# A change to a kernel

A Trainium2 kernel in raw Bass for eight cores. Each change is traced through the code before it is run; then its result is given, and at the end why.

## The inputs

From the reference program:

~~~python
kernel_name = 'mk_adaln_d1_jaxref_r8_8dbf39'
~~~

The reference program's inputs, by name, type and shape, before any split over the cores:

~~~text
L0_attn_x: float32 [8, 512, 128]
L0_attn_in_proj_w: float32 [256, 128]
L0_attn_in_proj_b: float32 [256]
L0_attn_conv_w: float32 [128, 1, 4]
L0_attn_conv_b: float32 [128]
L0_attn_A_log: float32 [128, 32]
L0_attn_B_w: float32 [32, 128]
L0_attn_B_b: float32 [32]
L0_attn_C_w: float32 [32, 128]
L0_attn_C_b: float32 [32]
L0_attn_dt_w: float32 [128, 128]
L0_attn_dt_b: float32 [128]
L0_attn_out_w: float32 [128, 128]
L0_attn_out_b: float32 [128]
L0_attn_ln_g: float32 [128]
L0_attn_ln_beta: float32 [128]
L0_ffn_Wg: float32 [128, 16]
L0_ffn_W1: float32 [16, 128, 256]
L0_ffn_b1: float32 [16, 256]
L0_ffn_W11: float32 [16, 128, 256]
L0_ffn_b11: float32 [16, 256]
L0_ffn_W2: float32 [16, 256, 128]
L0_ffn_b2: float32 [16, 128]
L0_ffn_Ws1: float32 [128, 512]
L0_ffn_bs1: float32 [512]
L0_ffn_Ws11: float32 [128, 512]
L0_ffn_bs11: float32 [512]
L0_ffn_Ws2: float32 [512, 128]
L0_ffn_bs2: float32 [128]
L0_c: float32 [8, 128]
L0_wmod: float32 [128, 768]
~~~

## The kernel

This version passes the check below. Parts that the changes do not touch are left out, as marked.

~~~python
from contextlib import ExitStack
import numpy as np
import concourse.bass as bass
from concourse import mybir
F32 = mybir.dt.float32
F32R = mybir.dt.float32r
ALU = mybir.AluOpType
ACT = mybir.ActivationFunctionType
AX = mybir.AxisListType
CORES = 8
T, D, N = 512, 128, 32
E, H, HS = 16, 256, 512
P = 128
TT = T // P
NB = 2
TB = T // NB
# ... lines 17 to 22 stand in the diff
UNITS = TILES // G
SHARED = HS // H
NE = SHARED + E
MH = H // P
WE = 2 * H + MH * D + 2 * MH
XPAD, KW = 2, 4
EPS = 1e-5
EULER = 2.718281828459045
LIMIT = 10.0
HUGE = 3e38
CONST = dict(ct=P, cols=16, ident=P, win=2 * D, wdt=D, wb=P, wc=P, alog_d=N, restart=TB, wout=D, wg=E,
             lng=D, lnb=D, order=E, ysel=2 * N - DL, sel=N, alog_t=TILES)
IN_B, CONV_W, CONV_B, B_B, C_B, DT_B, OUT_B, BS2 = 0, 2, 6, 7, 8, 9, 10, 11
SIZES = [6, 7, 7, 6, 6]
FIRST = [sum(SIZES[:i]) for i in range(len(SIZES))]
NG = len(SIZES)
GM = max(SIZES)
STEPS = NB * NG
NU = STEPS * KC
HALF = NU // NB
SEG = 2 * CHUNK + 1
BRING = CRING = 3
IRING = 2
# ... lines 46 to 49 left out
AHEAD = 3
# ... lines 51 to 53 left out
class Chain:
    def __init__(self, eng, sem):
        self.eng, self.sem, self.n = eng, sem, 0
    def __call__(self, ins):
        ins.then_inc(self.sem, 1)
        self.n += 1
    def wait(self, but=0):
        self.eng.wait_ge(self.sem, self.n - but)
def schedule():
    def share(n, k):
        return range(-(-n * k // KC), -(-n * (k + 1) // KC))
    def sums(u):
        step, k = divmod(u, KC)
        if k < 2 and (step == 0 or step % NG == 0):
            return [("ysum", (step - 1, range(SIZES[-1]), 3, 4))] if step and k == 0 else []
        of = step - 1 if k < 2 else step
        n = SIZES[of % NG]
        out = [("ysum", (of, range(n // 2) if k % 2 == 0 else range(n // 2, n), 2 - k // 2 * 2, 4 - k // 2 * 2))]
        return out + [("ysum", (of, range(n), 2, 3))] * (k == 3 and step % NG == NG - 1)
    def unit(u, beside=(), experts=None, late=(), before_d=(), last=False):
        step, k = divmod(u, KC)
# ... lines 75 to 91 stand in the diff
        if u >= HALF:
            out += list(before_d) + [("d", u)]
        ahead = u + (2 if u < HALF - 1 else 1)
        if ahead < NU and u != HALF - 2:
            out += [("exp", ahead)]
# ... lines 97 to 103 left out
        if k == KC - 1:
            out += [("load_c", step + CRING - 1)] * (CRING <= step + CRING - 1 < STEPS)
        if step + 1 < STEPS:
            n = SIZES[(step + 1) % NG]
            out += [("inv", (step + 1, j))
                    for j in (share(n, k) if step else range(AHEAD + (n - AHEAD) * max(k - 1, 0) // (KC - 1) * (k > 0),
# ... lines 110 to 116 stand in the diff
    def h1(x):
        return [("h1", x), ("act1", x)]
    def q(x):
        return [("q", x), ("gate", x)]
    def second_half(x):
        out = [("h11", x + 1)] * (NE + 1 < x + 1 < NB * NE) + [("hid", x)]
        if x + 2 < NB * NE:
            out += h1(x + 2)
        e = x - NE
        out += [("gate_t", 1)] * (e == 4) + [("b2", 1)] * (e == 5)
# ... lines 127 to 137 stand in the diff
            w += 1
        items += unit(u, beside)
    first = [([("seeds", 1)], [("gate_y", 0), ("mid0", 0)]),
             ([("warm", 6), ("mid1", 0)], [("mid2", 0), ("warm", 6), ("norm2", 0)]),
# ... lines 142 to 144 left out
    for u in range(HALF, NU):
# ... lines 146 to 150 left out
        else:
            beside = list(weights)
# ... lines 153 to 163 left out
    after = {NE + 1: [("mid5", 1)], NE + 2: [("fin", 0)], NB * NE - 1: [("rest", 1), ("last", 1)]}
# ... lines 165 to 167 left out
def build(nc, x, consts, wmod, wexp, b2, out):
    items = schedule()
    with ExitStack() as ctx:
        def sb(name, cols, dt=F32, parts=P):
# ... lines 172 to 182 left out
        def cst(name):
            a, z = at[name]
            return cs[:, a:z]
        def col(i, rows=slice(0, P)):
            return cs[rows, at["cols"][0] + i:at["cols"][0] + i + 1]
        wmod_sb, b2_sb = sb("wmod_sb", 6 * D), sb("b2_sb", D, F32, E)
        Wall = sb("WE", NE * WE)
        W = [Wall[:, k * WE:(k + 1) * WE] for k in range(NE)]
        bias_sb = sb("bias_sb", NE * 2 * MH)
        bcols = [sb(f"bcols{i}", KB) for i in range(2)]
        brows = [sb(f"brows{i}", P, F32R) for i in range(2)]
        bsel = sb("bsel", NBIAS, F32R)
        X, sct = sb("X", T), sb("sct", P)
# ... lines 196 to 202 left out
        XC = sb("XC", T + KW - 1)
        XS, ZG = sb("XS", T), sb("ZG", T)
        DT, C0, CC, U = sb("DT", T), sb("C0", T), sb("CC", T), sb("U", T)
        kap = sb("kap", NB * KC)
        bcb = sb("bcb", 1)
        BC = sb("BC", T, F32, 2 * N)
# ... lines 209 to 211 left out
        DD = [sb(f"DD{i}", GM * SEG) for i in range(2)]
        yg = sb("yg", TB)
        om, X2n = sb("om", TB), sb("X2n", TB)
# ... lines 215 to 229 left out
        with ExitStack() as ring:
            def rows_of(name, count):
                return [ring.enter_context(nc.sbuf_tensor(f"{name}{i}", [P, GM * TB], F32)) for i in range(count)]
            Bt, Ct, IV = rows_of("Bt", BRING), rows_of("Ct", CRING), rows_of("IV", IRING)
# ... lines 234 to 236 left out
        EB = [bank(f"e_{i}", 2) for i in range(2)]
        YSA = bank("y_sum")
        F0 = bank("f0")
        F12 = bank("f12", 2)
# ... lines 241 to 249 stand in the diff
        LG_PS = [F[2], EB[0][:, 512:1024]]
        GT_PS = [F[1], EB[1][:, 0:512]]
        WARM_PS = F[2][:, 0:TB]
        YACC = [YSA[:, TB:2 * TB], EB[1][:, 512:512 + TB]]
# ... lines 254 to 256 left out
        def eb_before(u):
            return u - (3 if u < HALF else 2)
        def h1_bank(x):
            return F[x % 2][:, :]
# ... lines 261 to 269 stand in the diff
            o_ps x2_ready xn2_ready h2T_ps h2T_ready lg_ps lg_read lgd_ready ex_ready gt_ready gT_ps gT_ready gd_stored
            h1_ps h11_ps a1_ready sg_ready acc_done b2_ps shared_done q_done hid_done second_done out_ready stored order_ready
            bcols_ready bsel_ready brows_ps bhi_ready brows_ready
            bias_in gab_in modb_ready pool_own b0_ps ub0_done h2H_ready h2L_ready hi_ready lo_ready lod_ready""".split()
        sems = {n: sem(n) for n in names}
        b_loaded = [sem(f"b_loaded{i}") for i in range(BRING)]
        w_loaded = [sem(f"w_loaded{e}") for e in range(NE)]
        c_loaded = [sem(f"c_loaded{i}") for i in range(CRING)]
        g_loaded = [sem(f"g_loaded{i}") for i in range(GRING)]
        bc_stored = [sem(f"bc_stored{i}") for i in range(NB)]
        def s(name):
            return sems[name]
        def blk(t, b):
            return t[:, b * TB:(b + 1) * TB]
        def tiles(ap, w=D):
            return ap.rearrange("p (j d) -> p j d", d=w)
        def where(u):
            step, k = divmod(u, KC)
            b, g = divmod(step, NG)
            return step, k, b, FIRST[g], SIZES[g]
        def inverses_before(step):
            return sum(SIZES[j % NG] for j in range(step))
# ... lines 292 to 297 stand in the diff
        def gate_row(eng, x):
            n = x - SHARED
            eng.wait_ge(s("sg_ready"), n - GRING + 1)
            eng.dma_start(gate_tile(n), GD[n:n + 1, :].broadcast_to([P, TB])
# ... lines 302 to 304 left out
        def _(sp):
            def consts_in(a, z, done):
                sp.dma_start(cs[:, a:z], consts[:, a:z]).then_inc(s(done), 16)
            sp.dma_start(X[:, :], x).then_inc(s("ld_x"), 16)
            consts_in(at["ident"][0], at["wdt"][0], "ld_id")
            sp.wait_ge(s("ld_x"), 16)
# ... lines 311 to 332 stand in the diff
                if what == "load_b":
                    sp.wait_ge(s("d_done"), KC * (i - BRING + 1))
                    rows(i, 0, Bt[i % BRING]).then_inc(b_loaded[i % BRING], 16)
                elif what == "load_c":
                    sp.wait_ge(s("ysum_done"), i - CRING + 1)
                    rows(i, N, Ct[i % CRING]).then_inc(c_loaded[i % CRING], 16)
# ... lines 339 to 347 left out
                elif what in ("fin", "last"):
                    sp.wait_ge(s("out_ready"), i + 1)
                    sp.dma_start(blk(out, i), blk(X2, i)).then_inc(s("stored"), 16)
            sp.wait_ge(s("stored"), 16 * NB)
        @block.gpsimd
        def _(pool):
            gp = nc.gpsimd
            own = Chain(pool, s("pool_own"))
            gp.memset(mexp[:, :], -0.5).then_inc(s("mexp_set"), 1)
            gp.memset(XC[:, :], 0.0).then_inc(s("xc_set"), 1)
            for t in bcols:
                gp.memset(t[:, :], 0.0).then_inc(s("bcols_ready"), 1)
            for t in DD:
                gp.memset(t[:, :], 0.0).then_inc(s("d_set"), 1)
            pool.wait_ge(s("d_set"), 2)
            for t in DD:
                gp.memset(segs(t, GM)[:, :, 0:1], HUGE).then_inc(s("d_set"), 1)
            pool.wait_ge(s("mexp_set"), 1)
            own(gp.memset(euler[:, :], EULER))
            def inv_std(n, w):
                pool.wait_ge(s("var_ready"), n + 1)
                gp.tensor_tensor(rstd[:, 0:w], ve[:, 0:w], mexp[:, 0:w], ALU.pow).then_inc(s("rstd_ready"), 1)
            inv_std(0, TT)
            pool.wait_ge(s("ld_id"), 16)
            gp.tensor_copy(y_order[:, :].rearrange("p (g u l) -> p g u l", g=G, l=DL),
                           cst("ident").rearrange("p (u g l) -> p g u l", g=G, l=DL)).then_inc(s("order_ready"), 1)
            pool.wait_ge(s("ld_c2"), 32)
            gp.tensor_scalar(experts[:, :], cst("order"), -1.0, float(E), ALU.mult, ALU.add).then_inc(s("experts_set"), 1)
# ... lines 376 to 384 stand in the diff
                    gp.tensor_tensor(r, r, u.unsqueeze(1).broadcast_to([P, n, CHUNK]), ALU.mult
                                     ).then_inc(s("ub_done"), 1)
                    if i == 14:
                        own.wait()
                        gp.tensor_tensor(tiles(XG[:, :]), tiles(X[:, :]), gbias[:, :].unsqueeze(1).broadcast_to([P, TT, D]),
                                         ALU.add).then_inc(s("xg_done"), 1)
# ... lines 391 to 413 stand in the diff
                                     ).then_inc(s("kap_ready"), 1)
                elif what == "u":
                    own(gp.tensor_scalar(blk(DT, i), blk(DT, i), -1.0 / LIMIT, None, ALU.mult))
                    own.wait()
                    gp.tensor_tensor(blk(U, i), blk(DT, i), blk(XS, i), ALU.mult).then_inc(s("u_ready"), 1)
                elif what == "guards":
                    pool.wait_ge(s("gab_in"), 2)
                    pool.wait_ge(s("ld_c2"), 32)
                    own(gp.tensor_scalar(sgn[:, :], gab[:, :], 0.0, 2.0, ALU.is_ge, ALU.mult))
                    own(gp.tensor_scalar(mag[:, :], mag[:, :], 0.25, None, ALU.max))
                    own.wait()
                    own(gp.tensor_scalar(sgn[:, :], sgn[:, :], -1.0, None, ALU.add))
                    own.wait()
                    own(gp.tensor_tensor(gab[:, :], sgn[:, :], mag[:, :], ALU.mult))
                    own.wait()
# ... lines 429 to 448 left out
                        gp.tensor_tensor(shift[:, :], shift[:, :], rstd[:, 0:BT], ALU.mult).then_inc(s("shift_ready"), 1)
# ... lines 450 to 466 left out
        def _(pe):
            mm, tr = nc.tensor.matmul, nc.tensor.transpose
            ident = cst("ident")
            pe.wait_ge(s("sct_ready"), 1)
            pe.wait_ge(s("ld_m1"), 16)
# ... lines 472 to 474 left out
            pe.wait_ge(s("ld_id"), 16)
            for j in range(TT):
                pe.wait_ge(s("xn_ready"), j + 1)
                tr(HT_PS[:, j * P:(j + 1) * P], Xn[:, j * P:(j + 1) * P], ident).then_inc(s("hT_ps"), 1)
            for n, r in enumerate(XC_PARTS):
                pe.wait_ge(s("hT_ready"), n + 1)
# ... lines 481 to 516 stand in the diff
                b, e = divmod(x, NE)
                to = [dst[:, m * TB:(m + 1) * TB] for m in range(MH)]
                if b == 0:
# ... lines 520 to 548 left out
            def second(x):
# ... lines 550 to 563 left out
                for m in range(MH):
                    for j in range(BT):
                        last = mm(to[:, j * D:(j + 1) * D], HID[x % 2][:, m * TB + j * P:m * TB + (j + 1) * P],
                                  W[e][:, 2 * H + m * D:2 * H + (m + 1) * D], start=alone and m == 0 and j == 0,
                                  stop=(alone or e == NE - 1) and m == MH - 1, skip_group_check=True)
                last.then_inc(s("second_done"), 1)
            for what, i in items:
                if what == "ysum":
# ... lines 572 to 585 stand in the diff
                    else:
                        pe.wait_ge(s("prod_done"), NU - 1)
                    for j in range(BT):
                        cols = slice(j * P, (j + 1) * P)
                        mm(O_PS[i][:, cols], blk(hbT, i)[:, cols], ident, start=j == 0, stop=False, skip_group_check=True)
                elif what == "mid0":
                    pe.wait_ge(s("yg_done"), i + 1)
                    if i == 0:
                        pe.wait_ge(s("ld_c2"), 32)
                    for j in range(BT):
                        cols = slice(j * P, (j + 1) * P)
                        last = mm(O_PS[i][:, cols], yg[:, cols], cst("wout"), start=False, stop=j == BT - 1, skip_group_check=True)
                    last.then_inc(s("o_ps"), 1)
                elif what == "mid3":
                    pe.wait_ge(s("xn2_ready"), i + 1)
                    for j in range(BT):
                        cols = slice(j * P, (j + 1) * P)
# ... lines 603 to 656 left out
        def _(act):
            A = nc.scalar.activation
            own = Chain(act, s("act_own"))
            a, z = at["ct"][0], at["ident"][0]
            act.dma_start(cs[:, a:z], consts[:, a:z]).then_inc(s("ld_ct"), 16)
            act.dma_start(wmod_sb[:, 0:2 * D], wmod[:, 0:2 * D]).then_inc(s("ld_m1"), 16)
            act.dma_start(wmod_sb[:, 2 * D:], wmod[:, 2 * D:]).then_inc(s("ld_m2"), 16)
            nc.scalar.preload_act_table_set("silu_and_others")
            act.wait_ge(s("ld_ct"), 16)
            A(sct[:, :], cst("ct"), ACT.Silu).then_inc(s("sct_ready"), 1)
            act.wait_ge(s("hT_ps"), TT)
            act.wait_ge(s("modc_ready"), 1)
            for r in XC_PARTS:
                A(hT[:, r], HT_PS[:, r], ACT.Identity, scale=CA, bias=SA).then_inc(s("hT_ready"), 1)
            act.wait_ge(s("xc_set"), 1)
            for n, r in enumerate(XC_PARTS):
# ... lines 673 to 711 stand in the diff
                                 scale=absA[:, n0 + j:n0 + j + 1])
                    if b and k == 0:
                        act.wait_ge(s("seed_ready"), 1 if step < STEPS - 1 else 2)
                        last = nc.scalar.copy(segs(eb(i), n)[:, :, 0], SC[:, n0:n0 + n])
                    last.then_inc(s("exp_done"), 1)
                elif what == "ratios":
                    ratios(i)
                elif what == "inv":
                    step, j = i
# ... lines 721 to 731 stand in the diff
                    A(mag[:, :], MODR_PS[:, 0:2 * D], ACT.Abs).then_inc(s("gab_in"), 1)
                    A(SB, MODC_PS[:, 0:1], ACT.Identity).then_inc(s("modb_ready"), 1)
                    A(CB, MODC_PS[:, 1:2], ACT.Identity, bias=1.0).then_inc(s("modb_ready"), 1)
                elif what == "mid0" and i == 0:
                    nc.scalar.preload_act_table_set("exp_and_others")
                elif what == "mid3":
                    act.wait_ge(s("modb_ready"), 2)
                    act.wait_ge(s("h2T_ps"), i + 1)
                    if i:
                        A(h2H[:, :], H2_PS[i][:, 0:TB], ACT.Identity, scale=CB, bias=SB).then_inc(s("h2H_ready"), 1)
                    A(h2T[i][:, :], H2_PS[i][:, 0:TB], ACT.Identity, scale=CB, bias=SB).then_inc(s("h2T_ready"), 1)
                elif what == "hi":
                    if i == DEDICATED:
                        act.wait_ge(s("prod_done"), NU)
                        act.wait_ge(s("ysum_done"), STEPS)
                    nc.scalar.copy(W1H[i][:, :], W[i][:, 0:2 * H]).then_inc(s("hi_ready"), 1)
                elif what == "norm2" and i == 0:
                    act.wait_ge(s("shift_ready"), 1)
                    for j in range(BT):
                        last = A(X2n[:, j * P:(j + 1) * P], X2[:, j * P:(j + 1) * P], ACT.Identity,
                                 scale=rstd[:, j:j + 1], bias=shift[:, j:j + 1])
# ... lines 753 to 773 left out
                elif what == "act1":
# ... lines 775 to 780 left out
                    else:
                        for m in range(MH):
                            last = A(S[i % SRING][:, m * TB:(m + 1) * TB], h1_bank(i)[:, m * TB:(m + 1) * TB], ACT.Silu,
                                     bias=W[e][:, WE_B1 + m:WE_B1 + m + 1])
                        last.then_inc(s("a1_ready"), 1)
        @block.vector
        def _(dve):
            V = nc.vector
            own = Chain(dve, s("dve_own"))
            def stats(src, n, w):
                for j in range(w):
                    own(V.bn_stats(st[:, 6 * j:6 * j + 6], src[:, j * P:(j + 1) * P]))
                own.wait()
                for j in range(w):
                    own(V.bn_aggr(mv[:, 2 * j:2 * j + 2], st[:, 6 * j:6 * j + 6]))
                own.wait()
                V.tensor_scalar(ve[:, 0:w], mv[:, 1:2 * w:2], EPS, None, ALU.add).then_inc(s("var_ready"), 1)
            dve.wait_ge(s("ld_x"), 16)
            stats(X, 0, TT)
            dve.wait_ge(s("rstd_ready"), 1)
            for j in range(TT):
                V.tensor_scalar(Xn[:, j * P:(j + 1) * P], X[:, j * P:(j + 1) * P], mv[:, 2 * j:2 * j + 1],
                                rstd[:, j:j + 1], ALU.subtract, ALU.mult).then_inc(s("xn_ready"), 1)
            dve.wait_ge(s("mod_ps"), 1)
            own(V.tensor_copy(mc[:, 0:2], MOD_PS[:, 0:2]))
            own.wait()
            own(V.tensor_scalar(CA, CA, 1.0, None, ALU.add))
            own(V.tensor_tensor(SAB, SA, col(OUT_B), ALU.add))
            own.wait()
            V.engine_nop().then_inc(s("modc_ready"), 1)
            own(V.tensor_copy(bcb[0:N, :], col(B_B, slice(0, N))))
# ... lines 812 to 871 stand in the diff
                    to = segs(eb(i), n)[:, :, 0]
                    if k:
                        if i == 1:
                            dve.wait_ge(s("r_ready"), 1)
                        own.wait()
                        own(V.tensor_tensor(to, segs(eb(i - 1), n)[:, :, SEG - 1],
                                            R[b][:, k * N + n0:k * N + n0 + n], ALU.mult))
                    elif b == 0:
                        own(V.memset(to, 0.0))
                elif what == "d":
# ... lines 882 to 890 stand in the diff
                    dve.wait_ge(s("d_done"), i + 1)
                    e = eb(i)[:, 0:n * SEG]
                    own(V.tensor_tensor_scan(e, DD[i % 2][:, 0:n * SEG], e, 0.0, ALU.subtract, ALU.min))
                elif what == "save":
                    step, k, b, n0, n = where(i)
                    own.wait()
                    V.tensor_copy(SC[:, n0:n0 + n], segs(eb(i), n)[:, :, SEG - 1]).then_inc(s("saved"), 1)
                elif what == "prod":
                    step, k, b, n0, n = where(i)
                    dve.wait_ge(s("wc_done"), i + 1)
# ... lines 901 to 908 stand in the diff
                elif what == "lo" and DEDICATED <= i < DEDICATED + LOWS:
                    dve.wait_ge(s("hi_ready"), i + 1)
                    V.tensor_tensor(W1L[i][:, :], W[i][:, 0:2 * H], W1H[i][:, :].bitcast(F32), ALU.subtract
                                    ).then_inc(s("lod_ready"), 1)
                elif what == "low_h2":
                    dve.wait_ge(s("h2H_ready"), 1)
                    dve.wait_ge(s("h2T_ready"), 2)
                    V.tensor_tensor(h2L[:, :], h2T[i][:, :], h2H[:, :].bitcast(F32), ALU.subtract).then_inc(s("h2L_ready"), 1)
                elif what == "gate_y":
                    dve.wait_ge(s("ysum_done"), NG * (i + 1))
                    V.scalar_tensor_tensor(out=yg[:, :], in0=YSA[:, 0:TB], scalar=LIMIT, in1=blk(ZG, i),
                                           op0=ALU.mult, op1=ALU.mult).then_inc(s("yg_done"), 1)
# ... lines 921 to 1056 left out
def lay_out(inputs):
# ... lines 1058 to 1066 left out
    cols = np.zeros((P, CONST["cols"]), np.float32)
# ... lines 1068 to 1070 left out
    cols[:, B_B] = np.tile(a("B_b"), DL)
    cols[:, C_B] = np.tile(a("C_b"), DL)
# ... lines 1073 to 1080 left out
    restart = np.ones(TB, np.float32)
# ... lines 1082 to 1090 left out
    for c in range(CORES):
        parts = dict(
# ... lines 1093 to 1101 left out
~~~

## The check

Each version is built for the chip and then run in the instruction-level simulator with its race detector on. The run must end, and the outputs must be finite and agree with the reference within bounds. A version can fail by a data race, a semaphore race, a deadlock, NaN or inf, wrong values, a read of memory that it has not written, or a refusal by the build. The simulator fills memory that was never written with NaN and refuses most reads of bytes that still belong to an earlier tile. The race detector takes semaphore waits and drains, with what follows from them, as order. Queue order serves between TensorE's matmuls and transposes, except in the row-tile case below; on another engine it does not order a compute instruction's write after an earlier compute instruction's read, whatever the distance. It also counts as data races, when nothing orders them, two engines on one PSUM bank and 32-partition quadrant, reads included; two matmuls from different row tiles of one tiling mode into one bank and quadrant; and two Pool instructions in which different Q7 cores both read or both write the same 16 partitions, the cores being counted from each operand's start partition. A wait on an engine's compute instruction covers its earlier compute instructions. Most reads of SBUF or PSUM bytes last written under another tensor's name are refused, padding included.

## Change 1, to the kernel above

~~~diff
--- before.py
+++ after.py
@@ -17,6 +17,8 @@
 BT = TB // P
 CHUNK = 64
 KC = TB // CHUNK
+PAIRS = 2
+PW = TB // PAIRS
 DL = P // N
 TILES = D // DL
 G = 4
@@ -75,17 +77,19 @@
         x = experts
         out = []
         if u < HALF:
-            out += [("d", u), ("seed", u)]
+            out += [("ub", 1)] * (u == 1) + [("d", u), ("seed", u)]
         else:
             if x is not None:
                 out += [("hid", x)] + [("h11", x + 1)] * (x + 1 < NE)
             out += [("seed", u)]
         if u == 1:
             out += [("ub", 2), ("ub", 3)]
-        elif u != 2 and u + 1 < NU:
+        elif u not in (0, 2) and u + 1 < NU:
             out += [("ub", u + 1)]
+        if u > 2:
+            out += [("prod", u - 1)]
         if u > 1:
-            out += [("prod", 0 if u == 2 else u - 1), ("wc", u)]
+            out += [("wc", u)]
         out += sums(u)
         if x is not None and not last:
             out += [("second", x)]
@@ -110,7 +114,7 @@
                                                              AHEAD + (n - AHEAD) * k // (KC - 1)))]
         out += [("scan", u)]
         if u == 2:
-            out += [("prod", 1)]
+            out += [("prod", 0), ("prod", 1)]
         if k == KC - 1 and u < HALF:
             out += [("save", u)]
         return out + list(late)
@@ -127,11 +131,12 @@
         out += [("second", x)] + [("acc", x - 1)] * (e > SHARED) + [("acc_shared", 1)] * (e == 7)
         low = DEDICATED + LOWS + e - LOW_FROM
         return out + [("lo", low)] * (DEDICATED + LOWS <= low < NE)
-    items = [("exp", 0), ("ub", 0), ("steps", 1), ("exp", 1), ("ratios", 0)]
+    items = [("exp", 0), ("ub", 0), ("exp", 1), ("ratios", 0), ("inv", (0, 0))]
     w = EARLY_W
     for u in range(HALF):
-        beside = {0: [("inv", (0, j)) for j in range(SIZES[0])] + [("inv", (1, j)) for j in range(AHEAD)], 4: [("store_rows", 1), ("load_bias", 0)], 6: [("soft", 1)],
-                  7: [("clip", 1)], 8: [("mods", 0), ("sums", 1)], 9: [("guards", 0), ("centre", 1)], 10: [("bias", 0), ("ratios", 1)], 11: [("u", 1)], 12: [("brows", 0)],
+        beside = {0: [("inv", (0, j)) for j in range(1, SIZES[0])] + [("inv", (1, j)) for j in range(AHEAD)], 3: [("xs", 1)],
+                  4: [("load_bias", 0), ("xr", 1)], 5: [("steps", 1)], 6: [("store_rows", 1)], 7: [("soft", 1)],
+                  8: [("clip", 1), ("mods", 0)], 9: [("guards", 0), ("sums", 1)], 10: [("bias", 0), ("centre", 1)], 11: [("ratios", 1), ("u", 1)], 12: [("brows", 0)],
                   14: [("bias_low", 0)], 16: [("res", 0)], 17: [("seeds", 0)]}.get(u, [])
         if u >= 4 and w < NE:
             beside = beside + [("load_w", w)]
@@ -241,9 +246,10 @@
         F = [F0, F12[:, 0:512], F12[:, 512:1024]]
         HT_PS, XC_PS, Z_PS = F[0], [F[1], F[2]], YSA
         MOD_PS, MODR_PS, MODC_PS = EB[0][:, 0:512], F[0], F[0][:, 2 * D:2 * D + 2]
-        DT_PS = [EB[1][:, 0:TB], YSA[:, 0:TB]]
-        BC_PS = [EB[1][:, 512:512 + TB], YSA[:, TB:2 * TB]]
-        B0_PS = F[1][:, 0:SIZES[0] * CHUNK]
+        DT0_PS = F[0][:, 0:CHUNK]
+        DT_PS = [EB[1][:, 0:TB], F[0][:, 0:TB]]
+        BC_PS = [EB[1][:, 512:512 + TB], F[0][:, TB:2 * TB]]
+        B_PS = [F[1][:, 0:SIZES[0] * CHUNK], F[2][:, 0:SIZES[0] * CHUNK]]
         XC_PARTS = [slice(0, TB + 2 * KW), slice(TB + 2 * KW, T)]
         O_PS = [F[0], EB[0][:, 0:512]]
         H2_PS = [F[1], EB[1][:, 0:512]]
@@ -261,9 +267,9 @@
         def h11_bank(x):
             b, e = divmod(x, NE)
             return [F[2][:, :], EB[0][:, 512:1024]][e % 2 if b else 0]
-        BCD = nc.dram_tensor("bc_rows", (NB * 2 * N, TB), F32).ap()
+        BCD = nc.dram_tensor("bc_rows", (NB * PAIRS * 2 * N, PW), F32).ap()
         GD = nc.dram_tensor("gate_rows", (E, TB), F32).ap()
-        names = """g_first clipped c0_ready saved seed_ready shift_ready experts_set ld_x ld_ct ld_id ld_c1 ld_c2 ld_m1 ld_m2 dve_own act_own mexp_set d_set xc_set var_ready rstd_ready
+        names = """xe_ready xd_ready xr_ready g_first clipped c0_ready saved seed_ready shift_ready experts_set ld_x ld_ct ld_id ld_c1 ld_c2 ld_m1 ld_m2 dve_own act_own mexp_set d_set xc_set var_ready rstd_ready
             xn_ready xg_done sct_ready mod_ps modr_ps modc_ready hT_ps hT_ready inp_ps xc_ready z_ready
             conv_done xs_ready dt_ps bc_ps dtv_ready dte_ready dtl_ready bc_ready c_ready u_ready kap_ready r_ready
             abs_in abs_ready exp_done inv_done ub_done wc_done d_done prod_done ysum_done yg_done
@@ -292,6 +298,9 @@
         def segs(t, n):
             return t[:, 0:n * SEG].rearrange("p (n e) -> p n e", e=SEG)
         def chunk(t, n, k):
+            pair = t[:, 0:n * TB].rearrange("p (h n t) -> p h n t", h=PAIRS, t=PW)[:, k // 2, :, :]
+            return pair[:, :, k % 2 * CHUNK:(k % 2 + 1) * CHUNK]
+        def inverse(t, n, k):
             return t[:, 0:n * TB].rearrange("p (n t) -> p n t", t=TB)[:, :, k * CHUNK:(k + 1) * CHUNK]
         def gate_tile(n):
             return GR[:, n % GRING * TB:(n % GRING + 1) * TB]
@@ -311,22 +320,28 @@
             consts_in(at["wdt"][0], at["wout"][0], "ld_c1")
             consts_in(at["wout"][0], loaded, "ld_c2")
             sp.dma_start(b2_sb[:, :], b2).then_inc(s("ld_c2"), 16)
-            def rows(step, row0, tile):
+            def pairs(b):
+                return BCD[b * PAIRS * 2 * N:(b + 1) * PAIRS * 2 * N, :].rearrange("(h r) t -> h r t", h=PAIRS)
+            def rows(step, row0, tile, parts=slice(0, PAIRS)):
                 b, g = divmod(step, NG)
                 n0, n = FIRST[g], SIZES[g]
-                r0 = b * 2 * N + row0 + n0
-                src = BCD[r0:r0 + n, :].rearrange("n t -> (n t)")
-                return sp.dma_start(tile[:, 0:n * TB], src.unsqueeze(0).broadcast_to([P, n * TB]))
+                src = pairs(b)[parts, row0 + n0:row0 + n0 + n, :].rearrange("h n t -> h (n t)")
+                dst = tile[:, 0:n * TB].rearrange("p (h x) -> p h x", h=PAIRS)[:, parts, :]
+                return sp.dma_start(dst, src.unsqueeze(0).broadcast_to([P, parts.stop - parts.start, n * PW]))
             def store_rows(b):
                 sp.wait_ge(s("bc_ready"), b + 1)
-                sp.dma_start(BCD[b * 2 * N:(b + 1) * 2 * N, :], blk(BC, b)).then_inc(bc_stored[b], 16)
+                sp.dma_start(pairs(b).rearrange("h r t -> r h t"), blk(BC, b).rearrange("r (h t) -> r h t", h=PAIRS)
+                             ).then_inc(bc_stored[b], 16)
                 sp.wait_ge(bc_stored[b], 16)
             def load_w(k):
                 sp.dma_start(W[k], wexp[k]).then_inc(w_loaded[k], 16)
             for k in range(EARLY_W):
                 load_w(k)
             store_rows(0)
-            for i in range(BRING):
+            rows(0, 0, Bt[0], slice(1, 2)).then_inc(b_loaded[0], 16)
+            rows(0, N, Ct[0], slice(0, 1)).then_inc(c_loaded[0], 16)
+            rows(0, N, Ct[0], slice(1, 2)).then_inc(c_loaded[0], 16)
+            for i in range(1, BRING):
                 rows(i, 0, Bt[i]).then_inc(b_loaded[i], 16)
                 rows(i, N, Ct[i]).then_inc(c_loaded[i], 16)
             for what, i in items:
@@ -376,9 +391,9 @@
             gp.tensor_tensor(bsel[:, :], cst("ident")[:, 0:NBIAS], cst("ident")[:, LOW:KB], ALU.add
                              ).then_inc(s("bsel_ready"), 1)
             for what, i in items:
-                if what == "ub" and i:
+                if what == "ub" and i > 1:
                     step, k, b, n0, n = where(i)
-                    pool.wait_ge(s("u_ready"), b + 1)
+                    pool.wait_ge(s("u_ready"), b + 2)
                     pool.wait_ge(b_loaded[step % BRING], 16 * (step // BRING + 1))
                     r = chunk(Bt[step % BRING], n, k)
                     u = U[:, b * TB + k * CHUNK:b * TB + (k + 1) * CHUNK]
@@ -391,23 +406,30 @@
                 elif what == "wc":
                     step, k, b, n0, n = where(i)
                     pool.wait_ge(s("inv_done"), inverses_before(step + 1))
-                    pool.wait_ge(c_loaded[step % CRING], 16 * (step // CRING + 1))
+                    parts = 1 if i < KC // PAIRS else 2 if step % CRING == 0 else 1
+                    pool.wait_ge(c_loaded[step % CRING], 16 * (step // CRING + parts))
                     r = chunk(Ct[step % CRING], n, k)
-                    gp.tensor_tensor(r, r, chunk(IV[step % IRING], n, k), ALU.mult).then_inc(s("wc_done"), 1)
+                    gp.tensor_tensor(r, r, inverse(IV[step % IRING], n, k), ALU.mult).then_inc(s("wc_done"), 1)
                 elif what == "seeds":
                     a, z = (0, FIRST[NG - 1]) if i == 0 else (FIRST[NG - 1], N)
                     pool.wait_ge(s("saved"), NG - 1 + i)
                     pool.wait_ge(s("r_ready"), 2)
                     gp.tensor_tensor(SC[:, a:z], SC[:, a:z], R[1][:, a:z], ALU.mult).then_inc(s("seed_ready"), 1)
+                elif what == "xs":
+                    pool.wait_ge(s("xe_ready"), 1)
+                    gp.tensor_scalar(om[:, :], om[:, :], 1.0, None, ALU.add).then_inc(s("xd_ready"), 1)
+                elif what == "xr":
+                    pool.wait_ge(s("xr_ready"), 1)
+                    gp.tensor_tensor(blk(XS, i), blk(XS, i), om[:, :], ALU.mult).then_inc(s("xs_ready"), 1)
                 elif what == "clip":
-                    pool.wait_ge(s("dtl_ready"), i + 1)
+                    pool.wait_ge(s("dtl_ready"), i + 2)
                     gp.tensor_scalar(blk(DT, i), blk(DT, i), 0.001, 0.2, ALU.max, ALU.min).then_inc(s("clipped"), 1)
                 elif what == "centre":
                     m = CHUNK // 2 - 1
                     pool.wait_ge(s("c0_ready"), 1)
                     c, c0 = (blk(t, i).rearrange("p (k t) -> p k t", k=KC) for t in (CC, C0))
                     gp.tensor_tensor(c, c0, c0[:, :, m:m + 1].broadcast_to([P, KC, CHUNK]), ALU.subtract).then_inc(s("c_ready"), 1)
-                    pool.wait_ge(s("c_ready"), i + 1)
+                    pool.wait_ge(s("c_ready"), i + 2)
                     own(gp.tensor_tensor(kap[:, i * KC:i * KC + 1], CC[:, i * TB - 1:i * TB], c0[:, 0:1, m], ALU.add))
                     own.wait()
                     gp.tensor_tensor(kap[:, i * KC + 1:(i + 1) * KC], c[:, 0:KC - 1, CHUNK - 1], c0[:, 1:KC, m], ALU.add
@@ -481,36 +503,32 @@
                 mm(XC_PS[n][:, r], cst("win")[:, 0:D], hT[:, r], start=True, stop=True).then_inc(s("inp_ps"), 1)
             mm(Z_PS[:, :], cst("win")[:, D:2 * D], hT[:, :], start=True, stop=True).then_inc(s("inp_ps"), 1)
             pe.wait_ge(s("ld_c1"), 16)
-            def steps(b):
-                pe.wait_ge(s("xs_ready"), b + 1)
-                if b:
-                    pe.wait_ge(s("z_ready"), 1)
+            def rows_ps(b):
                 cols = blk(XS, b)
                 mm(BC_PS[b][0:N, :], cst("wb")[:, 0:N], cols, start=True, stop=True)
                 mm(BC_PS[b][N:2 * N, :], cst("wc")[:, 0:N], cols, start=True, stop=True).then_inc(s("bc_ps"), 1)
-                mm(DT_PS[b], cst("wdt"), cols, start=True, stop=True).then_inc(s("dt_ps"), 1)
-            steps(0)
+            pe.wait_ge(s("xs_ready"), 1)
+            pe.wait_ge(s("hT_ready"), 3)
+            mm(DT0_PS, cst("wdt"), XS[:, 0:CHUNK], start=True, stop=True).then_inc(s("dt_ps"), 1)
+            rows_ps(0)
+            mm(DT_PS[0][:, CHUNK:TB], cst("wdt"), XS[:, CHUNK:TB], start=True, stop=True).then_inc(s("dt_ps"), 1)
             pe.wait_ge(s("xc_ready"), 2)
-            n = SIZES[0]
-            mm(B0_PS, col(B_B).broadcast_to([P, P]), ident[:, 0:n].unsqueeze(2).broadcast_to([P, n, CHUNK]), start=True,
-               stop=False, skip_group_check=True)
-            for j in range(n):
-                last = mm(B0_PS[:, j * CHUNK:(j + 1) * CHUNK], cst("wb")[:, j:j + 1].broadcast_to([P, P]), XS[:, 0:CHUNK],
-                          start=False, stop=j == n - 1, skip_group_check=True)
-            last.then_inc(s("b0_ps"), 1)
-            steps(1)
-            pe.wait_ge(s("ld_m2"), 16)
-            pe.wait_ge(s("hT_ready"), 3)
-            for m, src in enumerate((3, 4)):
-                mm(MODC_PS[:, m:m + 1], wmod_sb[:, src * D:(src + 1) * D], sct[:, 0:1], start=True, stop=True)
-            for m, src in enumerate((2, 5)):
-                last = mm(MODR_PS[:, m * D:(m + 1) * D], sct[:, :], wmod_sb[:, src * D:(src + 1) * D], start=True, stop=True)
-            last.then_inc(s("modr_ps"), 1)
+            pe.wait_ge(s("bc_ready"), 1)
+            for u in range(2):
+                for j in range(SIZES[0]):
+                    last = mm(B_PS[u][:, j * CHUNK:(j + 1) * CHUNK], ident[0:2 * N, j:j + 1].broadcast_to([2 * N, P]),
+                              BC[:, u * CHUNK:(u + 1) * CHUNK], start=j == 0, stop=j == SIZES[0] - 1, skip_group_check=True)
+                last.then_inc(s("b0_ps"), 1)
+            pe.wait_ge(s("z_ready"), 1)
             pe.wait_ge(s("order_ready"), 1)
+            def pair_row(step, j, h):
+                n = SIZES[step % NG]
+                return Ct[step % CRING][:, (h * n + j) * PW:(h * n + j + 1) * PW]
             def y_sum(step, states, cols, first):
                 for j in states:
                     last = mm(YSA[:, cols], y_order[:, :],
-                              Ct[step % CRING][:, j * TB + cols.start:j * TB + cols.stop],
+                              chunk(Ct[step % CRING], SIZES[step % NG], cols.start // CHUNK)[:, j, :] if cols.stop - cols.start == CHUNK
+                              else pair_row(step, j, cols.start // PW),
                               start=first and j == 0, stop=False, skip_group_check=True)
                 return last
             def first_layer(dst, x, c0):
@@ -572,14 +590,25 @@
                     step, states, k0, k1 = i
                     pe.wait_ge(s("prod_done"), KC * step + k1)
                     new = step % NG == 0 and k0 == 0
-                    if step == 0 and new:
-                        pe.wait_ge(s("dtv_ready"), 2)
-                        pe.wait_ge(s("bc_ready"), 2)
-                    elif new:
+                    if new and step:
                         pe.wait_ge(s("yg_done"), 1)
                     last = y_sum(step, states, slice(k0 * CHUNK, k1 * CHUNK), new)
                     if k1 == KC and states[-1] == SIZES[step % NG] - 1:
                         last.then_inc(s("ysum_done"), 1)
+                elif what == "steps":
+                    pe.wait_ge(s("dtv_ready"), 1)
+                    pe.wait_ge(s("xs_ready"), i + 1)
+                    rows_ps(i)
+                    mm(DT_PS[i], cst("wdt"), blk(XS, i), start=True, stop=True).then_inc(s("dt_ps"), 1)
+                elif what == "mods":
+                    pe.wait_ge(s("dtv_ready"), 3)
+                    pe.wait_ge(s("bc_ready"), 2)
+                    pe.wait_ge(s("ld_m2"), 16)
+                    for m, src in enumerate((3, 4)):
+                        mm(MODC_PS[:, m:m + 1], wmod_sb[:, src * D:(src + 1) * D], sct[:, 0:1], start=True, stop=True)
+                    for m, src in enumerate((2, 5)):
+                        last = mm(MODR_PS[:, m * D:(m + 1) * D], sct[:, :], wmod_sb[:, src * D:(src + 1) * D], start=True, stop=True)
+                    last.then_inc(s("modr_ps"), 1)
                 elif what == "res":
                     if i == 0:
                         pe.wait_ge(s("brows_ready"), 2)
@@ -673,39 +702,37 @@
                 act.wait_ge(s("inp_ps"), n + 1)
                 A(XC[:, XPAD + r.start:XPAD + r.stop], XC_PS[n][:, r], ACT.Identity, bias=col(IN_B)).then_inc(s("xc_ready"), 1)
             A(hbT[:, :], HT_PS[:, :], ACT.Identity, scale=CA, bias=SAB).then_inc(s("hT_ready"), 1)
-            def xs(b):
-                act.wait_ge(s("conv_done"), b + 1)
-                A(blk(XS, b), blk(XS, b), ACT.Silu).then_inc(s("xs_ready"), 1)
-            def soft(b):
-                act.wait_ge(s("dtv_ready"), b + 1)
-                A(blk(DT, b), blk(DT, b), ACT.Exp).then_inc(s("dte_ready"), 1)
-                act.wait_ge(s("dte_ready"), b + 1)
-                A(blk(DT, b), blk(DT, b), ACT.Ln, bias=1.0).then_inc(s("dtl_ready"), 1)
+            def soft(n, cols):
+                act.wait_ge(s("dtv_ready"), n)
+                A(DT[:, cols], DT[:, cols], ACT.Exp).then_inc(s("dte_ready"), 1)
+                act.wait_ge(s("dte_ready"), n)
+                A(DT[:, cols], DT[:, cols], ACT.Ln, bias=1.0).then_inc(s("dtl_ready"), 1)
             def ratios(b):
                 act.wait_ge(s("kap_ready"), b + 1)
                 for k in range(0 if b else 1, KC):
                     last = A(R[b][:, k * N:(k + 1) * N], (negA if b else absA)[:, :], ACT.Exp,
                              scale=kap[:, b * KC + k:b * KC + k + 1])
                 last.then_inc(s("r_ready"), 1)
-            xs(0)
+            act.wait_ge(s("conv_done"), 1)
+            A(blk(XS, 0), blk(XS, 0), ACT.Silu).then_inc(s("xs_ready"), 1)
             act.wait_ge(s("inp_ps"), 3)
             A(ZG[:, :], Z_PS[:, :], ACT.Silu, bias=col(IN_B + 1)).then_inc(s("z_ready"), 1)
-            xs(1)
             nc.scalar.preload_act_table_set("natural_log_exp_and_others")
             act.wait_ge(s("abs_in"), 1)
             own(A(absA[:, :], absA[:, :], ACT.Exp))
-            soft(0)
+            soft(1, slice(0, CHUNK))
             own.wait()
             own(A(negA[:, :], absA[:, :], ACT.Identity, scale=-1.0))
+            soft(2, slice(CHUNK, TB))
             own.wait()
             for what, i in items:
                 if what == "exp":
                     step, k, b, n0, n = where(i)
                     if i == 2:
-                        act.wait_ge(s("ub0_done"), 1)
+                        act.wait_ge(s("ub0_done"), 2)
                     elif i > 2:
                         act.wait_ge(s("prod_done"), eb_before(i) + 1)
-                    act.wait_ge(s("c_ready"), b + 1)
+                    act.wait_ge(s("c_ready"), b + 1 + (i > 0))
                     c = CC[:, b * TB + k * CHUNK:b * TB + (k + 1) * CHUNK].unsqueeze(2).broadcast_to([P, CHUNK, 2])
                     for j in range(n):
                         last = A(eb(i)[:, j * SEG + 1:(j + 1) * SEG].rearrange("p (t w) -> p t w", w=2), c, ACT.Exp,
@@ -721,11 +748,14 @@
                     b, g = divmod(step, NG)
                     if step >= IRING:
                         act.wait_ge(s("wc_done"), KC * (step - IRING + 1))
-                    act.wait_ge(s("c_ready"), b + 1)
+                    act.wait_ge(s("c_ready"), b + 2)
                     A(IV[step % IRING][:, j * TB:(j + 1) * TB], blk(CC, b), ACT.Exp,
                       scale=negA[:, FIRST[g] + j:FIRST[g] + j + 1]).then_inc(s("inv_done"), 1)
+                elif what == "xs":
+                    act.wait_ge(s("conv_done"), i + 1)
+                    A(om[:, :], blk(XS, i), ACT.Exp, scale=-1.0).then_inc(s("xe_ready"), 1)
                 elif what == "soft":
-                    soft(i)
+                    soft(i + 2, slice(i * TB, (i + 1) * TB))
                 elif what == "mods":
                     act.wait_ge(s("modr_ps"), 1)
                     A(gab[:, :], MODR_PS[:, 0:2 * D], ACT.Identity).then_inc(s("gab_in"), 1)
@@ -812,60 +842,67 @@
             own(V.tensor_copy(bcb[N:2 * N, :], col(C_B, slice(N, 2 * N))))
             dve.wait_ge(s("ld_c1"), 16)
             V.tensor_scalar(absA[:, :], cst("alog_d"), -5.0, 2.0, ALU.max, ALU.min).then_inc(s("abs_in"), 1)
-            def conv(b):
+            def conv(b, taps):
                 y = blk(XS, b)
-                def tap(k):
-                    return XC[:, b * TB + k:b * TB + k + TB]
-                own(V.tensor_scalar(y, tap(0), col(CONV_W), col(CONV_B), ALU.mult, ALU.add))
-                for k in range(1, KW):
-                    own.wait()
-                    ins = V.scalar_tensor_tensor(out=y, in0=tap(k), scalar=col(CONV_W + k), in1=y,
-                                                 op0=ALU.mult, op1=ALU.add)
+                for k in taps:
+                    x = XC[:, b * TB + k:b * TB + k + TB]
+                    if k == 0:
+                        own(V.tensor_scalar(y, x, col(CONV_W), col(CONV_B), ALU.mult, ALU.add))
+                        continue
+                    own.wait()
+                    ins = V.scalar_tensor_tensor(out=y, in0=x, scalar=col(CONV_W + k), in1=y, op0=ALU.mult, op1=ALU.add)
                     if k < KW - 1:
                         own(ins)
-                ins.then_inc(s("conv_done"), 1)
-            def steps(b):
+                    else:
+                        ins.then_inc(s("conv_done"), 1)
+            def rows_in(b):
                 dve.wait_ge(s("bc_ps"), b + 1)
-                if b:
-                    dve.wait_ge(s("dt_ps"), b + 1)
                 V.tensor_scalar(blk(BC, b), BC_PS[b][0:2 * N, :], bcb[0:2 * N, :], None, ALU.add
                                 ).then_inc(s("bc_ready"), 1)
-                dve.wait_ge(s("dt_ps"), b + 1)
-                V.tensor_scalar(blk(DT, b), DT_PS[b], col(DT_B), 0.0, ALU.add, ALU.min
-                                ).then_inc(s("dtv_ready"), 1)
-            def sums(b):
-                dt, c, c0, m = blk(DT, b), blk(CC, b), blk(C0, b), CHUNK // 2 - 1
-                dve.wait_ge(s("dtl_ready"), b + 1)
+            def dt_in(n, cols, ps):
+                dve.wait_ge(s("dt_ps"), n)
+                V.tensor_scalar(DT[:, cols], ps, col(DT_B), 0.0, ALU.add, ALU.min).then_inc(s("dtv_ready"), 1)
+            def sums(n, ks):
+                m, cols = CHUNK // 2 - 1, slice(ks.start * CHUNK, ks.stop * CHUNK)
+                dt = DT[:, cols]
+                dve.wait_ge(s("dtl_ready"), n)
                 own(V.tensor_scalar(dt, dt, 0.001, 0.2, ALU.max, ALU.min))
                 own.wait()
-                own(V.tensor_tensor_scan(c0, cst("restart"), dt, 0.0, ALU.mult, ALU.add))
+                own(V.tensor_tensor_scan(C0[:, cols], cst("restart")[:, cols], dt, 0.0, ALU.mult, ALU.add))
                 own.wait()
-                c, c0 = (v.rearrange("p (k t) -> p k t", k=KC) for v in (c, c0))
-                V.tensor_tensor(c, c0, c0[:, :, m:m + 1].broadcast_to([P, KC, CHUNK]), ALU.subtract
+                c, c0 = (t[:, cols].rearrange("p (k t) -> p k t", t=CHUNK) for t in (CC, C0))
+                V.tensor_tensor(c, c0, c0[:, :, m:m + 1].broadcast_to([P, len(ks), CHUNK]), ALU.subtract
                                 ).then_inc(s("c_ready"), 1)
-                V.scalar_tensor_tensor(out=blk(U, b), in0=dt, scalar=-1.0 / LIMIT, in1=blk(XS, b),
+                V.scalar_tensor_tensor(out=U[:, cols], in0=dt, scalar=-1.0 / LIMIT, in1=XS[:, cols],
                                        op0=ALU.mult, op1=ALU.mult).then_inc(s("u_ready"), 1)
-                dve.wait_ge(s("c_ready"), b + 1)
-                ka = kap[:, b * KC:(b + 1) * KC]
-                V.scalar_tensor_tensor(out=ka[:, 1:KC], in0=c[:, 0:KC - 1, CHUNK - 1], scalar=-1.0,
-                                       in1=c0[:, 1:KC, m], op0=ALU.mult, op1=ALU.subtract).then_inc(s("kap_ready"), 1)
             dve.wait_ge(s("xc_ready"), 1)
-            conv(0)
+            conv(0, range(KW))
             dve.wait_ge(s("xc_ready"), 2)
-            conv(1)
-            steps(0)
-            sums(0)
+            conv(1, range(2))
+            dt_in(1, slice(0, CHUNK), DT0_PS)
+            conv(1, range(2, 3))
+            rows_in(0)
+            dt_in(2, slice(CHUNK, TB), DT_PS[0][:, CHUNK:TB])
+            sums(1, range(0, 1))
+            sums(2, range(1, KC))
+            dve.wait_ge(s("c_ready"), 2)
+            c, c0 = (blk(t, 0).rearrange("p (k t) -> p k t", k=KC) for t in (CC, C0))
+            V.scalar_tensor_tensor(out=kap[:, 1:KC], in0=c[:, 0:KC - 1, CHUNK - 1], scalar=-1.0,
+                                   in1=c0[:, 1:KC, CHUNK // 2 - 1], op0=ALU.mult, op1=ALU.subtract).then_inc(s("kap_ready"), 1)
+            conv(1, range(3, KW))
             def pairs(ap):
                 return ap.rearrange("p (j k) -> p j k", j=BT)[:, :, 0:2].unsqueeze(3).broadcast_to([P, BT, 2, E])
             for what, i in items:
-                if what == "ub" and i == 0:
-                    dve.wait_ge(s("d_set"), 4)
-                    dve.wait_ge(s("b0_ps"), 1)
-                    dve.wait_ge(s("u_ready"), 1)
+                if what == "ub" and i < 2:
+                    if i == 0:
+                        dve.wait_ge(s("d_set"), 4)
+                    dve.wait_ge(s("b0_ps"), i + 1)
+                    dve.wait_ge(s("u_ready"), i + 1)
                     n = SIZES[0]
-                    V.tensor_tensor(segs(DD[0], n)[:, :, 1:SEG:2], B0_PS.rearrange("p (n t) -> p n t", t=CHUNK),
-                                    U[:, 0:CHUNK].unsqueeze(1).broadcast_to([P, n, CHUNK]), ALU.mult).then_inc(s("ub0_done"), 1)
-                    dve.wait_ge(s("ub0_done"), 1)
+                    V.tensor_tensor(segs(DD[i], n)[:, :, 1:SEG:2], B_PS[i].rearrange("p (n t) -> p n t", t=CHUNK),
+                                    U[:, i * CHUNK:(i + 1) * CHUNK].unsqueeze(1).broadcast_to([P, n, CHUNK]), ALU.mult
+                                    ).then_inc(s("ub0_done"), 1)
+                    dve.wait_ge(s("ub0_done"), i + 1)
                 elif what == "seed":
                     step, k, b, n0, n = where(i)
                     dve.wait_ge(s("exp_done"), i + 1)
@@ -882,9 +919,9 @@
                     step, k, b, n0, n = where(i)
                     d, e = segs(DD[i % 2], n)[:, :, 1:SEG:2], segs(eb(i), n)[:, :, 1:SEG:2]
                     dve.wait_ge(s("exp_done"), i + 1)
-                    if i:
-                        dve.wait_ge(s("ub_done"), i)
-                    V.tensor_tensor(d, e, chunk(Bt[step % BRING], n, k) if i else d, ALU.mult).then_inc(s("d_done"), 1)
+                    if i > 1:
+                        dve.wait_ge(s("ub_done"), i - 1)
+                    V.tensor_tensor(d, e, chunk(Bt[step % BRING], n, k) if i > 1 else d, ALU.mult).then_inc(s("d_done"), 1)
                 elif what == "scan":
                     step, k, b, n0, n = where(i)
                     own.wait()
@@ -901,8 +938,13 @@
                     own.wait()
                     r = chunk(Ct[step % CRING], n, k)
                     V.tensor_tensor(r, segs(eb(i), n)[:, :, 2:SEG:2], r, ALU.mult).then_inc(s("prod_done"), 1)
+                elif what == "xr":
+                    dve.wait_ge(s("xd_ready"), 1)
+                    V.reciprocal(om[:, :], om[:, :]).then_inc(s("xr_ready"), 1)
                 elif what == "steps":
-                    steps(i)
+                    dve.wait_ge(s("dt_ps"), i + 2)
+                    rows_in(i)
+                    dt_in(i + 2, slice(i * TB, (i + 1) * TB), DT_PS[i])
                 elif what == "sums":
                     dve.wait_ge(s("clipped"), 1)
                     V.tensor_tensor_scan(blk(C0, i), cst("restart"), blk(DT, i), 0.0, ALU.mult, ALU.add).then_inc(s("c0_ready"), 1)
~~~

### Trace

1. The hunks in order.
   - Constants: `PAIRS = 2`, `PW = 128`.
   - Schedule: `ub 1` moves to the head of unit 1. `prod 0` and `prod 1` both follow `scan 2`. Block 1's `xs`, `xr` and `steps` become items in units 3 to 5, and `soft`, `clip`, `sums`, `centre` and `u` shift later.
   - PSUM: `DT0_PS`, `DT_PS[1]` and `BC_PS[1]` go into F0. `B_PS` takes F1 and F2.
   - DRAM `bc_rows` becomes (b, h, row, 128). New semaphores are `xe_ready`, `xd_ready` and `xr_ready`.
   - `chunk` takes the pair layout; `inverse` keeps the old one for `IV`.
   - SP: `rows` takes `parts`, and step 0 gets half loads on `b_loaded[0]` and `c_loaded[0]`.
   - Pool: `ub` from i = 2, new `wc` counts, `xs`, `xr`.
   - PE: `rows_ps`, `DT0_PS`, two `B_PS` groups, `y_sum` addressing, `steps`, `mods`.
   - ACT: `soft(n, cols)`, `xs` by Exp, new `c_ready` counts.
   - DVE: split conv, `rows_in`, `dt_in`, `sums(n, ks)`, `ub 0/1`, `xr`, `steps`.

2. Schedule: can it deadlock around units 0 to 3? ACT's `exp 2` (unit 0) waits `ub0_done` 2, which DVE gives in unit 1 after `d 0`, `seed 0` and `scan 0`. Those need only `exp_done` 1, already issued. `exp 3` (unit 1) waits `prod_done` 1. `prod 0` stands after `scan 2`, which needs `exp_done` 3, the `exp 2` that precedes `exp 3`. `exp 4` (unit 2) needs `prod 1`, also in unit 2. `exp 5` needs `prod 2` in unit 3. The six inverses of step 0 are on ACT before `exp 3`. No cycle shows; the place where `wc 0` and `wc 1` are emitted is left out.

3. Are EB tiles reused too early? `exp 3` follows `prod 0`, which follows `seed 1` on DVE, the last reader of eb(0). `exp 4` follows `prod 1`, after `seed 2`. These orders hold by the `prod_done` waits.

4. F0: `DT0_PS` overwrites `HT_PS` after `hT_ready` 3 (two parts plus `hbT`), so ACT has finished. DVE reads `DT0_PS` after `dt_ps` 1, while PE writes `rows_ps(0)` and `DT_PS[0]` into the two other banks of EB[1]. PE's `steps` waits `dtv_ready` 1 before F0 again; DVE waits `dt_ps` 3 before reading either half of F0; `mods` waits `dtv_ready` 3 and `bc_ready` 2. Closed.

5. F1 and F2: `B_PS` is written after `xc_ready` 2, when ACT has read both `XC_PS` parts. The stationary operand is `ident[0:64, j:j+1]` broadcast, the moving one `BC[:, u*64:(u+1)*64]` on 64 partitions, after `bc_ready` 1. Row j is B with its bias, because `bcb` was added in `rows_in`. `start=j == 0` clears the bank once and the later j overwrite disjoint columns, as the Trainium skill's PSUM page allows. `exp 1` overwrites EB[1] after `c_ready` 2, which follows both DVE reads. YSA's first sum comes after PE's `z_ready` 1.

6. Counts from the split of block 0:
   - `dt_ps`, `dtv_ready`, `dte_ready` and `dtl_ready` each reach 3; waits are 1, 2 and `i + 2` = 3.
   - `c_ready`: two from DVE, the third from Pool after `c0_ready`. `exp 0` waits 1 and reads columns 0:64 only; other block-0 users wait 2; block 1 waits 3.
   - `u_ready`: 2 for block 0, 3 for block 1; Pool's `ub` waits `b + 2`.
   - `ub_done` starts at i = 2, and `d` waits `i - 1`: 1 for i = 2. All agree.

7. Is `DD[0]` safe at `ub 2`/`d 2`? Pool's `ub 2` writes `Bt`, and `d 2` writes `DD[0]`. `scan 0` read that buffer and is on the `own` chain; `seed 1` did `own.wait()` after it. Closed. `DD[1]` is first written by `ub 1` after `d_set` 4 was waited for.

8. Silu by hand: ACT writes `om = exp(-x)`, `xe_ready`; Pool adds 1, `xd_ready`; DVE takes the reciprocal, `xr_ready`; Pool multiplies `XS` and gives `xs_ready` 2. Each link is a wait. DVE's last tap for block 1 stands before the items and gives `conv_done` 2, which ACT awaits. The value is x/(1+exp(-x)). Pool's `u` reads `XS` after `own.wait()` on a later Pool instruction, which covers the product.

9. Pair layout: `store_rows` writes (h, r, t) from `BC` viewed as r (h t), and `rows` reads 2 × (n·128) elements into `tile` as p h (n t). `chunk(t, n, 3)` is half 1, columns 64:128. `y_sum` with k0, k1 = 0, 2 gives `pair_row(step, j, 0)`; 2, 4 gives h = 1; widths of 64 go through `chunk`. All index the same values. The missing half of `Bt[0]` (chunks 0 and 1) is not read: `d` takes `d` itself for i < 2.

10. Loads of step 0: `rows(0, 0, Bt[0], slice(1, 2)).then_inc(b_loaded[0], 16)` is one DMA, and the wait for 16 suits it. `Ct[0]` gets two:
    `rows(0, N, Ct[0], slice(0, 1)).then_inc(c_loaded[0], 16)`
    `rows(0, N, Ct[0], slice(1, 2)).then_inc(c_loaded[0], 16)`
    SP issues them back to back with no wait between. Totals: 16, 32, then 48 when step 3 refills slot 0.

11. The reader: `parts = 1 if i < KC // PAIRS else 2 if step % CRING == 0 else 1`, then `pool.wait_ge(c_loaded[step % CRING], 16 * (step // CRING + parts))`. For i = 0 and 1 this is `>= 16`; for i = 2 it is 32; for step 3 it is 48; for step 1 on slot 1 it is 16. Totals are right, but does 16 prove that half 0 has landed?

12. At 16, both DMAs may be in flight on `c_loaded[0]`. The Trainium skill's DMA page states that two DMAs in flight sharing one semaphore let the wait pass before the first has landed, because the later one's engine completions fill the count, and that completion is not FIFO per issuing engine. So the second half's increments can meet the wait that guards `Ct[0]` half 0. Does another order help? `wc 0` otherwise waits only `inv_done`, from ACT, which follows nothing of these DMAs. `b_loaded[0]` belongs to an earlier DMA and says nothing of either. Nothing closes it.

13. Is the pattern elsewhere harmless? `ld_c2` also takes two DMAs, but its printed waits ask for 32, the whole total. Slots 1 and 2 of `c_loaded` have one DMA in flight at a time, since `load_c` waits `ysum_done`. The partial wait at 16 is new with this change.

14. Forecast: deadlock, PSUM banks, counts and layout hold in the printed lines. The fault is `wc 0` and `wc 1` waiting for 16 on a semaphore that two unordered DMAs raise by 16 each. That is a wait which different increments can meet, independent of values; the possible stale read of `Ct[0]` is its consequence. A semaphore race is expected first.

Verdict before the run: it fails with a semaphore race (chance of passing: 13 in 100).

### Result

The version failed with a semaphore race.

~~~text
SemaphoreRace: Pool (I-175) waits for semaphore $220 c_loaded0 >= 16, which can be met by SP (I-62) (incremented it to 16) and also by SP (I-63) (incremented it to 32): on hardware the wait may pass after either.
~~~

## Trying a fix

Steps 11 and 12 found this fault: Pool's wait `c_loaded0 >= 16` can be met by SP's I-62 (to 16) or I-63 (to 32). Half 0 needs its own semaphore; waiting for 32 would lose the early start. The printed `ld_c2` waits already take the whole total.

~~~diff
--- before.py
+++ after.py
@@ -270,5 +270,5 @@
         BCD = nc.dram_tensor("bc_rows", (NB * PAIRS * 2 * N, PW), F32).ap()
         GD = nc.dram_tensor("gate_rows", (E, TB), F32).ap()
-        names = """xe_ready xd_ready xr_ready g_first clipped c0_ready saved seed_ready shift_ready experts_set ld_x ld_ct ld_id ld_c1 ld_c2 ld_m1 ld_m2 dve_own act_own mexp_set d_set xc_set var_ready rstd_ready
+        names = """c_first xe_ready xd_ready xr_ready g_first clipped c0_ready saved seed_ready shift_ready experts_set ld_x ld_ct ld_id ld_c1 ld_c2 ld_m1 ld_m2 dve_own act_own mexp_set d_set xc_set var_ready rstd_ready
             xn_ready xg_done sct_ready mod_ps modr_ps modc_ready hT_ps hT_ready inp_ps xc_ready z_ready
             conv_done xs_ready dt_ps bc_ps dtv_ready dte_ready dtl_ready bc_ready c_ready u_ready kap_ready r_ready
@@ -340,5 +340,5 @@
             store_rows(0)
             rows(0, 0, Bt[0], slice(1, 2)).then_inc(b_loaded[0], 16)
-            rows(0, N, Ct[0], slice(0, 1)).then_inc(c_loaded[0], 16)
+            rows(0, N, Ct[0], slice(0, 1)).then_inc(s("c_first"), 16)
             rows(0, N, Ct[0], slice(1, 2)).then_inc(c_loaded[0], 16)
             for i in range(1, BRING):
@@ -407,6 +407,8 @@
                     step, k, b, n0, n = where(i)
                     pool.wait_ge(s("inv_done"), inverses_before(step + 1))
-                    parts = 1 if i < KC // PAIRS else 2 if step % CRING == 0 else 1
-                    pool.wait_ge(c_loaded[step % CRING], 16 * (step // CRING + parts))
+                    if i < KC // PAIRS:
+                        pool.wait_ge(s("c_first"), 16)
+                    else:
+                        pool.wait_ge(c_loaded[step % CRING], 16 * (step // CRING + 1))
                     r = chunk(Ct[step % CRING], n, k)
                     gp.tensor_tensor(r, r, inverse(IV[step % IRING], n, k), ALU.mult).then_inc(s("wc_done"), 1)
~~~

`c_first` has one DMA, so 16 proves half 0. `c_loaded[0]` now gets 16 from half 1 and 32 from step 3's refill, which follows `ysum_done` and so `wc 3` and its wait; the formula with `+ 1` fits every slot. The patch needs one more semaphore, and a left-out user of the old counts is unlikely. The larger risk is a second fault in this wide change that the early stop hid. Chance of passing: 84 in 100.

The patched version produced NaN or inf.

~~~text
NonfiniteError: dt.float32@XS_set+256:[[512, 128], [1, 256]]_acted has 5 nonfinite elements, 0.0152587890625%
~~~

### A second try, on top of the first

The semaphore race is gone and a second fault that it hid now shows. The message names five nonfinite elements of `_acted` on `XS` at +256, a pattern of 128 × 256: block 1. The one activation printed on it is now `A(om[:, :], blk(XS, i), ACT.Exp, scale=-1.0)`, so the elements are likely its results. Change 1 put this in place of `Silu`; step 8 checked only the formula. Exp of -x exceeds fp32 once x lies below about -88.7, although x/(1+exp(-x)) itself tends to 0. A repair can bound x before Exp. The last tap of block 1 is the place: it gives `conv_done`. With x raised to at least -80, exp(80) is about 5.5e34 and the product about -1.4e-33, near the true 0. Block 0 keeps `Silu`.

~~~diff
--- before.py
+++ after.py
@@ -856,6 +856,10 @@
                     if k < KW - 1:
                         own(ins)
+                    elif b == 0:
+                        ins.then_inc(s("conv_done"), 1)
                     else:
-                        ins.then_inc(s("conv_done"), 1)
+                        own(ins)
+                        own.wait()
+                        V.tensor_scalar(y, y, -80.0, None, ALU.max).then_inc(s("conv_done"), 1)
             def rows_in(b):
                 dve.wait_ge(s("bc_ps"), b + 1)
~~~

ACT waits for `conv_done` 2, now given by the clamp, which itself waits for the last tap through `own`; the count stays 2 and the chain's later totals follow by themselves. Exp and the reciprocal stay finite, and values above -80 are unchanged. If a tap itself gave a nonfinite value, this would not cure it. Units after 3 have not been seen to run, so another hidden fault is the main risk. Chance of passing: 80 in 100.

The patched version passed the check.

The pass confirms that both faults are gone and agrees with the reading of `_acted`, but does not show which values overflowed; the patched version was not run on a chip. The two patches together add one semaphore and one `V.tensor_scalar` with a wait, and block 1's convolution results below -80 become -80. "step 8 checked only the formula" is false: step 8 also followed the waits. No run tested the clamp apart from the semaphore hunks.

## Why change 1 failed

The rule for the first fault comes from the message and the Trainium skill's DMA page: with two DMAs in flight on one semaphore, increments of the later can fill the count before the earlier has landed. Before the change one DMA filled `Ct[0]` for step 0, so 16 had one source. A chip could be harmed: `wc` may multiply `Ct[0]` bytes that have not landed, which the skill page reports as stale data seen on trn2.

The second fault has another rule, which the message shows: the simulator stops at a nonfinite result of an activation, an intermediate included, so a finite limit of the formula is not enough. Once Silu is built from Exp, an add, a reciprocal and a product, exp(-x) becomes an intermediate in `om` and can leave the fp32 range where the result would be almost zero. Before the change one `ACT.Silu` on `XS` gave the result and the kernel wrote no such intermediate. The bound on x keeps it finite. No run shows whether the final output would be wrong on a chip without the bound.

The trace in hindsight. Steps 10 to 12 decided the first result. The totals 16, 32 and 48 recount correctly, and step 11's "for i = 2 it is 32; for step 3 it is 48" holds, since `parts` is 2 there and step 3 gives 16 * (1 + 2).

Step 8 had the waits and the algebra right but never asked about the range of exp(-x). The race stopped the first run, so this fault showed only in the next. Step 14 names only the wait as the fault, which is half of what had to be mended.

Three side remarks are false, though no conclusion rests on them. Step 1 says that `u` shifts later, but `("u", 1)` stays in unit 11; it is `ratios` that moves there from unit 10. Step 3 calls `seed 1` the last reader of eb(0), but `prod 0` reads it later, and the `prod_done` wait covers that read. Step 7 says that `DD[1]` is first written by `ub 1`, but Pool's memsets write it earlier, and `d_set` 4 orders them.

Step 2 left the place of `wc 0` and `wc 1` open because those lines are left out. The patched version leaves the unit order of `prod`, `scan` and `ub` alone and ran to its end, so this order does not deadlock in the simulator. That run also speaks for the pair layout and the PSUM reuse, in the simulator only.

To carry over. When one load is split into two DMAs so that a consumer can start on the first part, check that the partial wait has a semaphore of its own, or that the second DMA is ordered after that wait or after the first DMA's completion. With both in flight, a count of 16 on a shared semaphore does not say which DMA landed. When a built-in function is replaced by a chain of operations, check the range of each intermediate as well as the formula.
